# A change to a kernel

A Trainium2 kernel in raw Bass. Each change is traced through the code before it is run; then its result is given, and at the end why.

## The inputs

From the reference program:

~~~python
kernel_name = 'mk_gnn_resnorm_d1_gnn_r64_adf00f'
_drawn_inputs = setup_inputs
def setup_inputs(seed: int=0):
    np.random.seed(seed)
    _w = jnp.asarray
    def _rec_inputs():
        import jax
        import jax.numpy as jnp
        _gk = jax.random.key(seed)
        x = -0.0001006 + 1 * jax.random.normal(jax.random.fold_in(_gk, 1), (100000, 96), jnp.float32)
        src = jax.random.randint(jax.random.fold_in(_gk, 2), (50000,), 0, 100000, jnp.int32)
        dst = jnp.minimum((100000 * jax.random.uniform(jax.random.fold_in(_gk, 3), (50000,)) ** 2.0).astype(jnp.int32), 99999)
        _o = jnp.argsort(dst, stable=True)
        src = src[_o]
        dst = dst[_o]
        edge_attr_32 = 0.000196303 + 1.00016 * jax.random.normal(jax.random.fold_in(_gk, 11), (50000, 32), jnp.float32)
        return (x, src, dst, edge_attr_32)
    x, src, dst, edge_attr_32 = _rec_inputs()
    def _L0_gnn_setup():
        import jax, jax.numpy as jnp
        import numpy as np
        N, E = (50000, 12500)
        DIN = DOUT = 96
        DE = 32
        def _egnn_conv(x, src, dst, edge_attr, W_msg, W_edge, W_root, b):
            msg = x[src] @ W_msg + edge_attr @ W_edge
            agg = jax.ops.segment_max(msg, dst, num_segments=x.shape[0])
            agg = jnp.where(jnp.isneginf(agg), 0.0, agg)
            return agg + x @ W_root + b
        key = jax.random.key(seed)
        ks = jax.random.split(key, 10)
        rn = lambda k, sh, sc: jax.random.normal(k, sh, jnp.float32) * sc
        return {'X': rn(ks[0], (N, DIN), 1.0), 'edge_index': jax.random.randint(ks[1], (2, E), 0, N, jnp.int32), 'edge_attr': rn(ks[2], (E, DE), 1.0), 'W1_msg': rn(ks[3], (DIN, DOUT), DIN ** (-0.5)), 'W1_edge': rn(ks[4], (DE, DOUT), DE ** (-0.5)), 'W1_root': rn(ks[5], (DIN, DOUT), DIN ** (-0.5)), 'b1': jnp.zeros((DOUT,), jnp.float32), 'W2_msg': rn(ks[6], (DOUT, DOUT), DOUT ** (-0.5)), 'W2_edge': rn(ks[7], (DE, DOUT), DE ** (-0.5)), 'W2_root': rn(ks[8], (DOUT, DOUT), DOUT ** (-0.5)), 'b2': jnp.zeros((DOUT,), jnp.float32)}
    _L0_gnn_all = _L0_gnn_setup()
    _L0_gnn_in = {k: v for k, v in _L0_gnn_all.items() if k in ('W1_msg', 'W1_edge', 'W1_root', 'b1', 'W2_msg', 'W2_edge', 'W2_root', 'b2')}
    del _L0_gnn_all
    return {'x': x, 'src': src, 'dst': dst, 'edge_attr_32': edge_attr_32, 'L0_gnn_W1_msg': _L0_gnn_in['W1_msg'], 'L0_gnn_W1_edge': _L0_gnn_in['W1_edge'], 'L0_gnn_W1_root': _L0_gnn_in['W1_root'], 'L0_gnn_b1': _L0_gnn_in['b1'], 'L0_gnn_W2_msg': _L0_gnn_in['W2_msg'], 'L0_gnn_W2_edge': _L0_gnn_in['W2_edge'], 'L0_gnn_W2_root': _L0_gnn_in['W2_root'], 'L0_gnn_b2': _L0_gnn_in['b2']}
def setup_inputs(seed=0):
    import zlib
    import numpy as np
    out = dict(_drawn_inputs(seed))
    spreads = {'L0_gnn_b1': (0.0, 0.1), 'L0_gnn_b2': (0.0, 0.1)}
    factors = {}
    for name, (base, spread) in spreads.items():
        noise = np.random.default_rng([zlib.crc32(name.encode()), seed]).standard_normal(out[name].shape)
        drawn = base * np.exp(spread * noise) if base else spread * noise
        out[name] = jnp.asarray(drawn.astype(out[name].dtype))
    for name, factor in factors.items():
        out[name] = (out[name] * factor).astype(out[name].dtype)
    return out
~~~

## The kernel

This version passes the check below. Parts that the changes do not touch are left out, as marked.

~~~python
from contextlib import ExitStack
import concourse.bass as bass
from concourse import mybir
F32 = mybir.dt.float32
BF16 = mybir.dt.bfloat16
I32 = mybir.dt.int32
ALU = mybir.AluOpType
ACT = mybir.ActivationFunctionType
AX_X = mybir.AxisListType.X
P = 128
GROUP = 4
RI = 16
SB = P * RI
SPARE = 2 * SB
SLOPE = 0.01
EPS = 1e-5
BIG = 3.3895313892515355e38
DMA = 16
LAST = 6
META_STEPS = 21
NORM_STEPS = 3
BACK_STEP = 1
SCAN = GROUP * P
def gnn(nc, x, src, dst, edge_attr, weights, out):
    N, D = x.shape
    E, DE = edge_attr.shape
    K = D + DE
    NSB, E_LEFT = divmod(E, SB)
    NBL, N_LEFT = divmod(N, SB)
    EJ = 8
    EP, NP = E_LEFT // EJ, N_LEFT // RI
    assert K == P and EP * EJ == E_LEFT and NP * RI == N_LEFT and EP <= P and NP <= P
    assert NSB % 2 == 0 and NBL == 2 * NSB and NBL % LAST == 0
    HALF = RI // 2
    NG = RI // GROUP
    EG_LEFT = EJ // GROUP
    SB_USES = (NSB // 2 + 1, NSB // 2)
    EDGE_GROUPS = NSB * NG + EG_LEFT
    BLOCKS = NBL + 1
    MP = 125
    MC = E // MP
    assert MP * MC == E
    with ExitStack() as ctx:
        def sb(name, shape, dt):
            return ctx.enter_context(nc.sbuf_tensor(name, shape, dt))
        def psum(name, shape):
            return ctx.enter_context(nc.psum_tensor(name, shape, F32))
        def sem(name):
            return ctx.enter_context(nc.semaphore(name))
        def sems(name, n=2):
            return [sem(f"{name}{i}") for i in range(n)]
        root = [nc.dram_tensor(f"root{i}", (N + SPARE, D), F32, kind="Internal").ap() for i in range(2)]
        rows_to_dram = nc.dram_tensor("scatter_rows", (E,), I32, kind="Internal").ap()
        keep_dram = nc.dram_tensor("keep_row", (E,), BF16, kind="Internal").ap()
        needs_dram = nc.dram_tensor("needs_table", (BLOCKS, 2), I32, kind="Internal").ap()
# ... lines 56 to 64 left out
        src_now = sb("src_now", [P, 2, RI], I32)
        rows_now = sb("rows_now", [P, 2, RI], I32)
        stats = sb("stats", [P, RI, 6], F32)
        small = sb("small", [P, 2, 6, RI], F32)
        slopes = sb("slopes", [P, 1], F32)
        eps = sb("eps", [P, 1], F32)
        first = sb("first", [P, NSB + 1], I32)
        below = sb("below", [P, 2, NSB + 1], F32)
        share = sb("share", [P, 2, NSB + 1], F32)
        bound_i = sb("bound_i", [P, 1], I32)
        bound = sb("bound", [P, 1], F32)
        needs = sb("needs", [P, 2], I32)
        needs_f = sb("needs_f", [P, 2], F32)
        gathered = [shared[:, i * RI * K:(i + 1) * RI * K].rearrange("p (r k) -> p r k", k=K) for i in range(2)]
# ... lines 79 to 90 left out
        def meta(i, dt):
            a = flat[0:MP, meta_at - (i + 1) * MC:meta_at - i * MC]
            return a if dt is F32 else a.bitcast(dt)
        this_dst, next_dst, prev_dst, number = (meta(i, I32) for i in range(4))
# ... lines 95 to 105 left out
        preset, dst_in, meta_step, meta_out = sem("preset"), sem("dst_in"), sem("meta_step"), sem("meta_out")
        numbered, spare_zeroed = sem("numbered"), sem("spare_zeroed")
# ... lines 108 to 111 left out
        src_staged, rows_in, edges_turned = sems("src_staged"), sems("rows_in"), sems("edges_turned")
        attr_in, attr_placed = sem("attr_in"), sem("attr_placed")
        et_full, et_free, et_scaled = sems("et_full", NG - 1), sems("et_free"), sems("et_scaled")
        em_full, em_free = sem("em_full"), sem("em_free")
        keep_in, scan_part, scanned = sem("keep_in"), sem("scan_part"), sem("scanned")
        eb_full, eb_free = sem("eb_full"), sem("eb_free")
        pool_open = sem("pool_open")
        rows_staged = sems("rows_staged")
        staged, scattered = sems("staged"), [sems("scattered_a"), sems("scattered_b")]
        last_in, leaky_done = sems("last_in", 3), sem("leaky_done")
        y_full, y_free = sems("y_full", NG), [sems("y_free_a", NG), sems("y_free_b", NG)]
        vec_step, var_done, dev_done = sem("vec_step"), sem("var_done"), sem("dev_done")
        inverted, scaled = sem("inverted"), sem("scaled")
        out_stored = sems("out_stored")
        def blocks(a, width):
            return a[0:NBL * SB, :].rearrange("(b p r) d -> b p (r d)", p=P, r=width)
        def rows_left(a):
            return a[NBL * SB:N, :].rearrange("(p r) d -> p (r d)", r=RI)
# ... lines 130 to 138 left out
        dst_row = dst.rearrange("(a e) -> a e", a=1)
        LAYER_ROWS = ((NSB // 2 * RI + EJ) * DMA, NSB // 2 * RI * DMA)
        class Slot:
            def __init__(self, layer, it, odd):
                self.layer, self.odd, self.full = layer, odd, it is not None
                self.s = 2 * it + odd if self.full else NSB
                self.half = it if self.full else NSB // 2
                self.use = layer * SB_USES[odd] + self.half
                self.order = layer * (NSB + 1) + self.s
                self.ep, self.ej = (P, RI) if self.full else (EP, EJ)
                self.egroups = NG if self.full else EG_LEFT
                self.cols = self.ep * self.ej
                self.np = P if self.full else NP
                self.nblocks = 2 if self.full else 1
                self.ngroups = NG * self.nblocks
            def block(self, k):
                return 2 * self.s + k
            def block_use(self, k):
                return self.layer * (NSB + (1 if k == 0 else 0)) + self.s
            def ngroup_use(self, j):
                return self.layer * BLOCKS * (NG // 2) + self.block(j // NG) * (NG // 2) + (j % NG) // 2
            def root_use(self, j):
                return self.layer * BLOCKS + self.block(j // NG)
            def egroup_use(self, q):
                return self.layer * (EDGE_GROUPS // 2) + self.s * (NG // 2) + q // 2
            def egroup(self, q):
                return self.layer * EDGE_GROUPS + self.s * NG + q
            def rows(self):
                return self.layer * LAYER_ROWS[self.odd] + (self.half * RI + self.ej) * DMA
            def nodes_turned(self, j):
                if j % NG == NG - 1:
                    return block_turned[j // NG], self.block_use(j // NG) + 1
                return nt_full[j % NG], self.root_use(j) + 1
            def edges_turned(self, q):
                if q == self.egroups - 1:
                    return edges_turned[self.odd], self.use + 1
                return et_full[q], (self.order if q == 0 else self.layer * NSB + self.s) + 1
            def stages(self):
                if self.layer:
                    return SB_USES[self.odd] + (self.half + 1) * DMA
                return self.half + 1
            def scan_parts(self):
                return self.layer * (NSB * (NG - 1) + EG_LEFT - 1) + self.s * (NG - 1)
        def slots(body, eng, layer):
            for odd in range(2):
                body(Slot(layer, 0, odd))
            with eng.Fori(1, NSB // 2) as it:
                for odd in range(2):
                    body(Slot(layer, it, odd))
            body(Slot(layer, None, 0))
        def staggered(body, eng, layer):
            body(None, Slot(layer, 0, 0), None)
            body(Slot(layer, 0, 0), Slot(layer, 0, 1), None)
            body(Slot(layer, 0, 1), Slot(layer, 1, 0), Slot(layer, 0, 0))
            with eng.Fori(1, NSB // 2 - 1) as it:
                body(Slot(layer, it, 0), Slot(layer, it, 1), Slot(layer, it - 1, 1))
                body(Slot(layer, it, 1), Slot(layer, it + 1, 0), Slot(layer, it, 0))
            end = NSB // 2 - 1
            body(Slot(layer, end, 0), Slot(layer, end, 1), Slot(layer, end - 1, 1))
            body(Slot(layer, end, 1), Slot(layer, None, 0), Slot(layer, end, 0))
            body(Slot(layer, None, 0), None, Slot(layer, end, 1))
            body(None, None, Slot(layer, None, 0))
        def counts(t, n, back):
            groups = t.egroups if t else 0, n.ngroups if n else 0, back.egroups if back else 0
            return *groups, max(groups[0] + 1, groups[1] + 1, (BACK_STEP if t else 0) + groups[2])
        def stage(eng, t, copy):
            if isinstance(t.s, int) and t.s == 0:
                eng.wait_ge(block_turned[0], (t.layer + 1) * (NSB + 1))
                eng.wait_ge(block_turned[1], (t.layer + 1) * NSB)
            eng.wait_ge(eb_free, t.egroup(t.egroups))
            eng.wait_ge(scattered[t.layer][t.odd], t.half * RI * DMA)
            tiles = bass.ds(t.s * RI, t.ej)
            to, of = nodes_in[0:t.ep, t.odd, 0:t.ej * D], hold[0:t.ep, tiles, :].rearrange("p r d -> p (r d)")
            copy(to, of).then_inc(staged[t.odd], DMA if t.layer else 1)
        def root_to_sbuf(eng, t, j):
            bank, half = j % 2, (j % NG) // 2
            eng.wait_ge(no_full[bank], t.ngroup_use(j) + 1)
            if j % 2 == 0:
                eng.wait_ge(root_stored[half], DMA * t.root_use(j))
            at = slice((j % 2) * GROUP * D, (j % 2 + 1) * GROUP * D)
            to, of = root_out[0:t.np, half, at], no_ps[bank][0:t.np, 0:GROUP * D]
            return lambda copy: copy(to, of).then_inc(no_free[bank], 1)
        class Last:
            def __init__(self, it, k):
                it, k = it + k // LAST, k % LAST
                self.b = LAST * it + k
                self.use2, self.use3 = it * (LAST // 2) + k // 2, it * (LAST // 3) + k // 3
                self.k2, self.k3 = k % 2, k % 3
                self.full = not (isinstance(self.b, int) and self.b == NBL)
                self.n = P if self.full else NP
                self.there = not (isinstance(self.b, int) and self.b >= BLOCKS)
        def last_phase(eng, body):
            for k in range(LAST):
                body(0, k)
            with eng.Fori(1, NBL // LAST - 1) as it:
                for k in range(LAST):
                    body(it, k)
            for k in range(LAST + 1):
                body(NBL // LAST - 1, k)
        block = ctx.enter_context(nc.Block())
        @block.sync
        def _(sp):
            sp.dma_start(src_all[:, 0:NSB * RI].rearrange("p (s r) -> p s r", r=RI), src_full).then_inc(src_in, DMA)
            sp.wait_ge(preset, 1)
            sp.dma_start(src_all[0:EP, NSB * RI:NSB * RI + EJ], src_left).then_inc(src_in, DMA)
            for layer in range(2):
                w_msg, w_e, w_r, bias = weights[4 * layer:4 * layer + 4]
# ... lines 246 to 248 left out
                sp.dma_start(w_root[D:D + 1, layer, :], bias.rearrange("(a d) -> a d", a=1)).then_inc(weights_in, DMA)
            sp.dma_start(this_dst, dst.rearrange("(p c) -> p c", c=MC)).then_inc(dst_in, DMA)
            sp.wait_ge(preset, 3)
            last = (MP - 1) * MC
            sp.dma_start(next_dst[0:MP - 1, :], dst[1:last + 1].rearrange("(p c) -> p c", c=MC)).then_inc(dst_in, DMA)
            sp.dma_start(next_dst[MP - 1:MP, 0:MC - 1], dst_row[:, last + 1:E]).then_inc(dst_in, DMA)
            sp.dma_start(prev_dst[0:1, 1:MC], dst_row[:, 0:MC - 1]).then_inc(dst_in, DMA)
            sp.dma_start(prev_dst[1:MP, :], dst[MC - 1:E - 1].rearrange("(p c) -> p c", c=MC)).then_inc(dst_in, DMA)
            with nc.allow_non_contiguous_dma(reason="the first dst of each superblock"):
                sp.dma_start(first[0:BLOCKS, :], dst_row[:, 0:E:SB].to_broadcast([BLOCKS, NSB + 1])).then_inc(dst_in, DMA)
            sp.wait_ge(zeroed, 1)
            for layer in range(2):
                for i in range(SPARE // SB):
                    to = root[layer][N + i * SB:N + (i + 1) * SB, :].rearrange("(p r) d -> p (r d)", r=RI)
                    sp.dma_start(to, zero_rows).then_inc(spare_zeroed, DMA)
            sp.wait_ge(meta_step, META_STEPS)
            sp.dma_start(rows_to_dram.rearrange("(p c) -> p c", c=MC), target).then_inc(meta_out, DMA)
            sp.dma_start(keep_dram.rearrange("(p c) -> p c", c=MC), keep_all).then_inc(meta_out, DMA)
            sp.dma_start(needs_dram, needs[0:BLOCKS, :]).then_inc(meta_out, DMA)
            def loads(t):
                h = h_of[t.layer]
                for k in range(t.nblocks):
# ... lines 271 to 275 left out
                    if k == 0:
                        sp.wait_ge(attr_placed, t.order)
                        if t.full:
                            sp.dma_start(attr[:], attr_full[t.s]).then_inc(attr_in, DMA)
                        else:
                            sp.dma_start(attr[0:EP, 0:EJ * DE], attr_left).then_inc(attr_in, DMA)
            def load_rows(t):
                if t.layer:
                    stage(sp, t, sp.dma_start)
                sp.wait_ge(scattered[t.layer][t.odd], t.half * RI * DMA)
                if t.full:
                    sp.dma_start(rows_now[:, t.odd, :], to_full[t.s]).then_inc(rows_staged[t.odd], DMA)
                else:
                    sp.dma_start(rows_now[0:EP, t.odd, 0:EJ], to_left).then_inc(rows_staged[t.odd], DMA)
            for layer in range(2):
                slots(loads, sp, layer)
                slots(load_rows, sp, layer)
                if layer == 0:
                    for odd in range(2):
                        sp.wait_ge(scattered[0][odd], LAYER_ROWS[odd])
        @block.gpsimd
        def _(pool):
            nc.gpsimd.memset(ident[:], 0.0).then_inc(numbered, 1)
            pool.wait_ge(numbered, 1)
            nc.gpsimd.affine_select(out=ident[:], in_=ident[:], compare_op=ALU.not_equal, fill=1.0, base=0,
                                    pattern=[[-1, P]], channel_multiplier=1).then_inc(ident_done, 1)
            nc.gpsimd.iota(number, pattern=[[1, MC]], base=0, channel_multiplier=MC).then_inc(numbered, 1)
            nc.gpsimd.iota(bound_i[:], pattern=[[0, 1]], base=SB, channel_multiplier=SB).then_inc(numbered, 1)
            def gather(t):
                pool.wait_ge(src_staged[t.odd], t.layer * SB_USES[0] + t.half + 1)
                pool.wait_ge(edges_turned[t.odd], t.use)
                pool.sem_inc(pool_open, 1)
                for i in range(t.ej):
                    nc.gpsimd.indirect_dma_start(
                        out=gathered[t.odd][0:t.ep, i, 0:D], out_offset=None, in_=h_of[t.layer],
                        in_offset=bass.IndirectOffsetOnAxis(ap=src_now[0:t.ep, t.odd, i:i + 1], axis=0),
                    ).then_inc(rows_in[t.odd], DMA)
            def scatter(t):
                pool.wait_ge(staged[t.odd], t.stages())
                pool.wait_ge(rows_staged[t.odd], DMA * (t.use + 1))
                pool.sem_inc(pool_open, 1)
                for i in range(t.ej):
                    nc.gpsimd.indirect_dma_start(
                        out=root[t.layer],
                        out_offset=bass.IndirectOffsetOnAxis(ap=rows_now[0:t.ep, t.odd, i:i + 1], axis=0),
                        in_=nodes_in[0:t.ep, t.odd, i * D:(i + 1) * D], in_offset=None, compute_op=ALU.add,
                    ).then_inc(scattered[t.layer][t.odd], DMA)
            for layer in range(2):
                slots(gather, pool, layer)
                pool.wait_ge(spare_zeroed, 2 * (SPARE // SB) * DMA)
                for half in range(2):
                    pool.wait_ge(root_stored[half], (layer + 1) * BLOCKS * DMA)
                slots(scatter, pool, layer)
                for odd in range(2):
                    pool.wait_ge(scattered[layer][odd], LAYER_ROWS[odd])
        @block.tensor
        def _(pe):
            pe.wait_ge(ident_done, 1)
            pe.wait_ge(weights_in, 8 * DMA)
            pe.wait_ge(zeroed, 2)
            def turn_nodes(t, j):
                k, g, bank = j // NG, j % NG, j % 2
                if g == 0:
                    pe.wait_ge(block_in[k], DMA * (t.block_use(k) + 1))
                pe.wait_ge(nt_free[bank], t.ngroup_use(j))
                for i in range(GROUP):
                    at = (g * GROUP + i) * D
                    last = nc.tensor.transpose(nt_ps[bank][0:D, i * t.np:(i + 1) * t.np],
                                               nodes_in[0:t.np, k, at:at + D], ident[0:t.np, 0:t.np])
                last.then_inc(t.nodes_turned(j)[0], 1)
            def root_of(t, j):
                bank = j % 2
                pe.wait_ge(nt_free[bank], t.ngroup_use(j) + 1)
                pe.wait_ge(no_free[bank], t.ngroup_use(j))
                for i in range(GROUP):
                    last = nc.tensor.matmul(no_ps[bank][0:t.np, i * D:(i + 1) * D],
                                            nodes_t[0:D + 1, bank, i * t.np:(i + 1) * t.np],
                                            w_root[0:D + 1, t.layer, :], start=True, stop=True)
                last.then_inc(no_full[bank], 1)
            def turn_edges(t, q):
                bank = q % 2
                if q == 0:
                    pe.wait_ge(rows_in[t.odd], t.rows())
                    pe.wait_ge(attr_placed, t.order + 1)
                pe.wait_ge(et_free[bank], t.egroup_use(q))
                for i in range(GROUP):
                    last = nc.tensor.transpose(et_ps[bank][:, i * t.ep:(i + 1) * t.ep],
                                               gathered[t.odd][0:t.ep, q * GROUP + i, :], ident[0:t.ep, 0:t.ep])
                last.then_inc(t.edges_turned(q)[0], 1)
            def messages(t, q):
                bank = q % 2
                pe.wait_ge(et_free[bank], t.egroup_use(q) + 1)
                pe.wait_ge(em_free, t.egroup(q))
                ins = nc.tensor.matmul(em_ps[0:D, 0:GROUP * t.ep], w_edge[:, t.layer, :],
                                       edges_t[:, 0:GROUP * t.ep], start=True, stop=True)
                ins.then_inc(em_full, 1)
            def turn_back(t, q):
                pe.wait_ge(scanned, t.order + 1)
                pe.wait_ge(eb_free, t.egroup(q))
                for i in range(GROUP):
                    cols = msgs[t.odd][0:D, q * GROUP + i:t.cols:t.ej]
                    last = nc.tensor.transpose(eb_ps[0:t.ep, i * D:(i + 1) * D], cols, ident[0:D, 0:D])
                last.then_inc(eb_full, 1)
            def slot(t, n, back):
                egroups, ngroups, bgroups, steps = counts(t, n, back)
# ... lines 381 to 391 left out
                        turn_back(back, j - first_back)
            for layer in range(2):
                staggered(slot, pe, layer)
            pe.wait_ge(eb_free, 2 * EDGE_GROUPS)
            def add(it, k):
                t = Last(it, k)
                pe.wait_ge(leaky_done, t.b + 1)
                for g in range(NG):
                    pe.wait_ge(y_free[t.k2][g], t.use2)
                    cols = slice(g * GROUP * D, (g + 1) * GROUP * D)
                    y = y_ps[t.k2][g][0:t.n, 0:GROUP * D]
                    nc.tensor.matmul(y, ident[0:t.n, 0:t.n], last_x[t.k3][0:t.n, cols], start=True, stop=False)
                    nc.tensor.matmul(y, ident[0:t.n, 0:t.n], last_root[t.k3][0:t.n, cols], start=False,
                                     stop=True).then_inc(y_full[g], 1)
            last_phase(pe, add)
        @block.scalar
        def _(act):
            act.wait_ge(meta_out, 3 * DMA)
            def read_nodes(t, j):
                bank = j % 2
                act.wait_ge(*t.nodes_turned(j))
                act.wait_ge(no_full[bank], t.ngroup_use(j))
                cols = slice(0, GROUP * t.np)
                nc.scalar.activation(nodes_t[0:D, bank, cols], nt_ps[bank][0:D, cols], ACT.Copy,
                                     scale=SLOPE if t.layer else 1.0,
                                     ).then_inc((nt_scaled if t.layer else nt_free)[bank], 1)
            def read_edges(t, q):
                bank = q % 2
                act.wait_ge(*t.edges_turned(q))
                act.wait_ge(em_full, t.egroup(q))
                cols = slice(0, GROUP * t.ep)
                nc.scalar.activation(edges_t[:, cols], et_ps[bank][:, cols], ACT.Copy,
                                     scale=slopes[:, 0:1] if t.layer else 1.0,
                                     ).then_inc((et_scaled if t.layer else et_free)[bank], 1)
            def read_messages(t, q):
                act.wait_ge(em_full, t.egroup(q) + 1)
                if q == 0:
                    act.wait_ge(scanned, t.order)
                    view = keep_full[t.s] if t.full else keep_left
                    act.dma_start(keep[0:D, 0:t.cols], view.to_broadcast([D, t.cols])).then_inc(keep_in, DMA)
                to = msgs[t.odd][0:D, 0:t.cols].rearrange("d (p r) -> d p r", r=t.ej)[:, :, q * GROUP:(q + 1) * GROUP]
                nc.scalar.activation(to, em_ps[0:D, 0:GROUP * t.ep].rearrange("d (i p) -> d p i", i=GROUP),
                                     ACT.Copy).then_inc(em_free, 1)
            def read_root(t, j):
                root_to_sbuf(act, t, j)(nc.scalar.copy)
            def store_root(t, j):
                half = (j % NG) // 2
                act.wait_ge(no_free[0], t.ngroup_use(j - 1) + 1)
                act.wait_ge(no_free[1], t.ngroup_use(j) + 1)
                view = root[t.layer]
                at = slice(half * HALF * D, (half + 1) * HALF * D)
                if t.full:
                    to = blocks(view, RI)[t.block(j // NG)][:, at]
                else:
                    to = rows_left(view)[:, at]
                act.dma_start(to, root_out[0:t.np, half, :]).then_inc(root_stored[half], DMA)
            def slot(t, n, back):
                egroups, ngroups, bgroups, steps = counts(t, n, back)
# ... lines 450 to 460 left out
                            store_root(n, j - 2)
                    if t and j == 1:
                        store_root(t, t.ngroups - 1)
            for layer in range(2):
                staggered(slot, act, layer)
                if layer == 0:
                    slots(lambda t: stage(act, t, nc.scalar.copy), act, layer)
            act.wait_ge(eb_full, 2 * EDGE_GROUPS)
            def load(t, before=None):
                need = [act.value_load(needs_dram[bass.ds(t.b, 1), odd:odd + 1], min_val=1, max_val=LAYER_ROWS[odd])
                        for odd in range(2)]
                if before:
                    act.wait_ge(y_full[NG - 1], before.b + 1)
                for odd in range(2):
                    act.wait_ge(scattered[1][odd], need[odd])
                x_at = blocks(x, RI)[t.b] if t.full else rows_left(x)
                root_at = blocks(root[1], RI)[t.b] if t.full else rows_left(root[1])
                act.dma_start(last_root[t.k3][0:t.n, :], root_at).then_inc(last_in[t.k3], DMA)
                act.dma_start(last_x[t.k3][0:t.n, :], x_at).then_inc(last_in[t.k3], DMA)
            def deviation(t):
                act.wait_ge(var_done, t.b + 1)
                nc.scalar.activation(small[0:t.n, t.k2, 3, :], small[0:t.n, t.k2, 2, :], ACT.Sqrt,
                                     bias=eps[0:t.n, 0:1]).then_inc(dev_done, 1)
            def normalise(t, g):
                for i in range(GROUP):
                    r = g * GROUP + i
                    last = nc.scalar.activation(
                        last_out[t.k2][0:t.n, r * D:(r + 1) * D], y_ps[t.k2][g][0:t.n, i * D:(i + 1) * D],
                        ACT.Identity, bias=small[0:t.n, t.k2, 5, r:r + 1], scale=small[0:t.n, t.k2, 4, r:r + 1])
                last.then_inc(y_free[t.k2][g], 1)
            def finish(it, k):
                t, following, ahead = Last(it, k), Last(it, k + 1), Last(it, k + 4)
                act.wait_ge(scaled, t.b + 1)
                act.wait_ge(out_stored[t.k2], DMA * t.use2)
                for g in range(NG):
                    if g == NG - 1 and following.there:
                        deviation(following)
                    normalise(t, g)
                    if g == 0 and ahead.there:
                        load(ahead, following)
                act.wait_ge(y_free[t.k2][NG - 1], t.use2 + 1)
                out_at = blocks(out, RI)[t.b] if t.full else rows_left(out)
                act.dma_start(out_at, last_out[t.k2][0:t.n, :]).then_inc(out_stored[t.k2], DMA)
            for k in range(3):
                load(Last(0, k))
# ... lines 506 to 508 left out
            for k2 in range(2):
                act.wait_ge(out_stored[k2], DMA * ((BLOCKS + 1 - k2) // 2))
        @block.vector
        def _(dve):
# ... lines 513 to 519 left out
            nc.vector.memset(slopes[D:K, :], 1.0)
            nc.vector.memset(msgs[1][0:D, SB - 1:SB], -BIG).then_inc(zeroed, 1)
            def stage_src(s, odd, before):
                dve.wait_ge(rows_in[odd], before)
                nc.vector.tensor_copy(src_now[:, odd, :], src_all[:, bass.ds(s * RI, RI)]).then_inc(src_staged[odd], 1)
            def link(ins):
                link.n += 1
                ins.then_inc(meta_step, 1)
                dve.wait_ge(meta_step, link.n)
            link.n = 0
            def metadata():
                dve.wait_ge(dst_in, 6 * DMA)
                dve.wait_ge(numbered, 3)
                link(nc.vector.tensor_tensor(same_next, this_dst, next_dst, ALU.is_equal))
                link(nc.vector.tensor_scalar(number, number, SPARE - 1, None, ALU.bitwise_and))
                link(nc.vector.tensor_scalar(spare, number, float(N), None, ALU.add))
                link(nc.vector.tensor_tensor(step, spare, this_dst, ALU.subtract))
                link(nc.vector.tensor_tensor(step, step, same_next, ALU.mult))
                link(nc.vector.tensor_tensor(target, step, this_dst, ALU.add))
                link(nc.vector.tensor_tensor(same_prev, this_dst, prev_dst, ALU.is_equal))
                link(nc.vector.tensor_scalar(same_prev, same_prev, -0.5, 2.0, ALU.add, ALU.mult))
                link(nc.vector.tensor_scalar(keep_all, same_prev, BIG, None, ALU.mult))
                link(nc.vector.tensor_copy(bound[:], bound_i[:]))
                link(nc.vector.memset(share[:], 0.0))
                link(nc.vector.memset(share[:, 0, 0:NSB:2], float(RI * DMA)))
                link(nc.vector.memset(share[:, 1, 1:NSB:2], float(RI * DMA)))
                link(nc.vector.memset(share[:, 0, NSB:NSB + 1], float(EJ * DMA)))
                for odd in range(2):
                    link(nc.vector.tensor_scalar(below[0:BLOCKS, odd, :], first[0:BLOCKS, :], bound[0:BLOCKS, 0:1],
                                                 None, ALU.is_lt))
                    link(nc.vector.tensor_tensor(below[0:BLOCKS, odd, :], below[0:BLOCKS, odd, :],
                                                 share[0:BLOCKS, odd, :], ALU.mult))
                    link(nc.vector.tensor_reduce(needs_f[0:BLOCKS, odd:odd + 1], below[0:BLOCKS, odd, :], AX_X, ALU.add))
                link(nc.vector.tensor_scalar(needs[0:BLOCKS, :], needs_f[0:BLOCKS, :], 1.0, None, ALU.max))
                assert link.n == META_STEPS
            def place_attr(t):
                dve.wait_ge(attr_in, DMA * (t.order + 1))
                dve.wait_ge(edges_turned[t.odd], t.use)
                nc.vector.tensor_copy(gathered[t.odd][0:t.ep, 0:t.ej, D:K],
                                      attr[0:t.ep, 0:t.ej * DE].rearrange("p (r k) -> p r k", k=DE),
                                      ).then_inc(attr_placed, 1)
            def leaky_nodes(t, j):
                bank, cols = j % 2, slice(0, GROUP * t.np)
                dve.wait_ge(nt_scaled[bank], t.ngroup_use(j) - BLOCKS * (NG // 2) + 1)
                nc.vector.tensor_tensor(nodes_t[0:D, bank, cols], nt_ps[bank][0:D, cols], nodes_t[0:D, bank, cols],
                                        ALU.max).then_inc(nt_free[bank], 1)
            def leaky_edges(t, q):
                bank, cols = q % 2, slice(0, GROUP * t.ep)
                dve.wait_ge(et_scaled[bank], t.egroup_use(q) - EDGE_GROUPS // 2 + 1)
                nc.vector.tensor_tensor(edges_t[:, cols], et_ps[bank][:, cols], edges_t[:, cols],
                                        ALU.max).then_inc(et_free[bank], 1)
            def read_root(t, j):
                root_to_sbuf(dve, t, j)(nc.vector.tensor_copy)
# ... lines 573 to 585 left out
            def read_back(t, q):
                dve.wait_ge(eb_full, t.egroup(q) + 1)
                if t.full:
                    to = hold[:, bass.ds(t.s * RI + q * GROUP, GROUP), :]
                else:
                    to = hold[0:EP, NSB * RI + q * GROUP:NSB * RI + (q + 1) * GROUP, :]
                nc.vector.tensor_copy(to, eb_ps[0:t.ep, 0:GROUP * D].rearrange("p (r d) -> p r d", d=D)).then_inc(eb_free, 1)
            def slot(t, n, back):
# ... lines 594 to 598 left out
                for j in range(max(steps, egroups + 1 + scans)):
# ... lines 600 to 612 left out
                    if 0 <= j - egroups - 1 < scans:
                        scan(t, j - egroups - 1)
            dve.wait_ge(src_in, 2 * DMA)
            for layer in range(2):
                if layer == 0:
                    stage_src(0, 0, 0)
                    stage_src(1, 1, 0)
                    metadata()
                    dve.wait_ge(meta_out, 3 * DMA)
                    dve.wait_ge(spare_zeroed, 2 * (SPARE // SB) * DMA)
                else:
                    stage_src(0, 0, LAYER_ROWS[0])
                    stage_src(1, 1, LAYER_ROWS[1])
                staggered(slot, dve, layer)
            def leaky(t):
                dve.wait_ge(last_in[t.k3], 2 * DMA * (t.use3 + 1))
                r = last_root[t.k3][0:t.n, :]
                nc.vector.scalar_tensor_tensor(r, r, SLOPE, r, ALU.mult, ALU.max).then_inc(leaky_done, 1)
            def moments(it, k):
                t, ahead = Last(it, k), Last(it, k + 2)
                mean, diff, var, dev, inv, shift = (small[0:t.n, t.k2, i, :] for i in range(6))
                def step_done(ins, i):
                    ins.then_inc(vec_step, 1)
                    dve.wait_ge(vec_step, t.b * NORM_STEPS + i + 1)
                for g in range(NG):
                    dve.wait_ge(y_full[g], t.b + 1)
                    for i in range(GROUP):
                        last = nc.vector.bn_stats(stats[0:t.n, g * GROUP + i, :],
                                                  y_ps[t.k2][g][0:t.n, i * D:(i + 1) * D])
                step_done(last, 0)
                even, odd = stats[0:t.n, :, 1], stats[0:t.n, :, 4]
                if not (isinstance(t.b, int) and t.b < 2):
                    dve.wait_ge(y_free[t.k2][NG - 1], t.use2)
                nc.vector.tensor_tensor(diff, even, odd, ALU.subtract)
                nc.vector.tensor_tensor(mean, even, odd, ALU.add)
                step_done(nc.vector.tensor_tensor(var, stats[0:t.n, :, 2], stats[0:t.n, :, 5], ALU.add), 1)
                step_done(nc.vector.scalar_tensor_tensor(diff, diff, 0.25, diff, ALU.mult, ALU.mult), 2)
                nc.vector.scalar_tensor_tensor(var, var, 1.0 / D, diff, ALU.mult, ALU.add).then_inc(var_done, 1)
                if ahead.there:
                    leaky(ahead)
                dve.wait_ge(dev_done, t.b + 1)
                nc.vector.reciprocal(inv, dev).then_inc(inverted, 1)
                dve.wait_ge(inverted, t.b + 1)
                nc.vector.scalar_tensor_tensor(shift, mean, -0.5, inv, ALU.mult, ALU.mult).then_inc(scaled, 1)
            dve.wait_ge(eb_free, 2 * EDGE_GROUPS)
            leaky(Last(0, 0))
            leaky(Last(0, 1))
            last_phase(dve, moments)
_WEIGHTS = [f"L0_gnn_{w}" for w in ("W1_msg", "W1_edge", "W1_root", "b1", "W2_msg", "W2_edge", "W2_root", "b2")]
_INS = ["x", "src", "dst", "edge_attr_32"] + _WEIGHTS
def kernel(**inputs):
# ... lines 664 to 669 left out
    for name in _INS:
        a = _np.ascontiguousarray(inputs[name])
        arrays[f"in_{name}_dram"] = a
        args.append(nc.dram_tensor(f"in_{name}_dram", a.shape, _mybir.dt.from_np(a.dtype), kind="ExternalInput").ap())
    shape = inputs["x"].shape
    out = nc.dram_tensor("out_0_dram", tuple(shape), _mybir.dt.float32, kind="ExternalOutput").ap()
# ... lines 676 to 679 left out
~~~

## The check

Each version is built for the chip and then run in the instruction-level simulator with its race detector on. The run must end, and the outputs must be finite and agree with the reference within bounds. A version can fail by a data race, a semaphore race, a deadlock, NaN or inf, wrong values, a read of memory that it has not written, or a refusal by the build. The simulator fills memory that was never written with NaN and refuses most reads of bytes that still belong to an earlier tile. The race detector takes semaphore waits and drains, with what follows from them, as order. Queue order serves between TensorE's matmuls and transposes, except in the row-tile case below; on another engine it does not order a compute instruction's write after an earlier compute instruction's read, whatever the distance. It also counts as data races, when nothing orders them, two engines on one PSUM bank and 32-partition quadrant, reads included; two matmuls from different row tiles of one tiling mode into one bank and quadrant; and two Pool instructions in which different Q7 cores both read or both write the same 16 partitions, the cores being counted from each operand's start partition. A wait on an engine's compute instruction covers its earlier compute instructions. Most reads of SBUF or PSUM bytes last written under another tensor's name are refused, padding included.

## Change 1, to the kernel above

~~~diff
--- before.py
+++ after.py
@@ -17,7 +17,7 @@
 BIG = 3.3895313892515355e38
 DMA = 16
 LAST = 6
-META_STEPS = 21
+META_STEPS = 22
 NORM_STEPS = 3
 BACK_STEP = 1
 SCAN = GROUP * P
@@ -68,8 +68,8 @@
         small = sb("small", [P, 2, 6, RI], F32)
         slopes = sb("slopes", [P, 1], F32)
         eps = sb("eps", [P, 1], F32)
-        first = sb("first", [P, NSB + 1], I32)
-        below = sb("below", [P, 2, NSB + 1], F32)
+        ends = sb("ends", [P, NSB + 1], I32)
+        reach = sb("reach", [P, 2, NSB + 1], F32)
         share = sb("share", [P, 2, NSB + 1], F32)
         bound_i = sb("bound_i", [P, 1], I32)
         bound = sb("bound", [P, 1], F32)
@@ -115,7 +115,7 @@
         em_full, em_free = sem("em_full"), sem("em_free")
         keep_in, scan_part, scanned = sem("keep_in"), sem("scan_part"), sem("scanned")
         eb_full, eb_free = sem("eb_full"), sem("eb_free")
-        pool_open = sem("pool_open")
+        pool_open, stage_open = sem("pool_open"), sem("stage_open")
         rows_staged = sems("rows_staged")
         staged, scattered = sems("staged"), [sems("scattered_a"), sems("scattered_b")]
         last_in, leaky_done = sems("last_in", 3), sem("leaky_done")
@@ -173,10 +173,6 @@
                 if q == self.egroups - 1:
                     return edges_turned[self.odd], self.use + 1
                 return et_full[q], (self.order if q == 0 else self.layer * NSB + self.s) + 1
-            def stages(self):
-                if self.layer:
-                    return SB_USES[self.odd] + (self.half + 1) * DMA
-                return self.half + 1
             def scan_parts(self):
                 return self.layer * (NSB * (NG - 1) + EG_LEFT - 1) + self.s * (NG - 1)
         def slots(body, eng, layer):
@@ -186,6 +182,27 @@
                 for odd in range(2):
                     body(Slot(layer, it, odd))
             body(Slot(layer, None, 0))
+        class Turn:
+            def __init__(self, layer, it, odd):
+                self.layer, self.half, self.odd = layer, it, odd
+                number = 2 * it + odd
+                self.first = isinstance(number, int) and number == 0
+                self.full = not (isinstance(number, int) and number == (0 if layer else NSB))
+                self.s = NSB - number if layer else number
+                self.use = layer * SB_USES[odd] + it
+                self.ep, self.ej = (P, RI) if self.full else (EP, EJ)
+                self.before = 0 if isinstance(it, int) and it == 0 else it * RI * DMA
+                if layer and not odd and not self.first:
+                    self.before = self.before - (RI - EJ) * DMA
+                self.held = EDGE_GROUPS * (layer + 1) if layer or not self.full else (self.s + 1) * NG
+                self.staged = SB_USES[odd] + (it + 1) * DMA if layer else it + 1
+        def turns(body, eng, layer):
+            for odd in range(2):
+                body(Turn(layer, 0, odd))
+            with eng.Fori(1, NSB // 2) as it:
+                for odd in range(2):
+                    body(Turn(layer, it, odd))
+            body(Turn(layer, NSB // 2, 0))
         def staggered(body, eng, layer):
             body(None, Slot(layer, 0, 0), None)
             body(Slot(layer, 0, 0), Slot(layer, 0, 1), None)
@@ -202,11 +219,13 @@
             groups = t.egroups if t else 0, n.ngroups if n else 0, back.egroups if back else 0
             return *groups, max(groups[0] + 1, groups[1] + 1, (BACK_STEP if t else 0) + groups[2])
         def stage(eng, t, copy):
-            if isinstance(t.s, int) and t.s == 0:
+            if t.first:
                 eng.wait_ge(block_turned[0], (t.layer + 1) * (NSB + 1))
                 eng.wait_ge(block_turned[1], (t.layer + 1) * NSB)
-            eng.wait_ge(eb_free, t.egroup(t.egroups))
-            eng.wait_ge(scattered[t.layer][t.odd], t.half * RI * DMA)
+            eng.wait_ge(scattered[t.layer][t.odd], t.before)
+            eng.wait_ge(eb_free, t.held)
+            if t.layer:
+                eng.sem_inc(stage_open, 1)
             tiles = bass.ds(t.s * RI, t.ej)
             to, of = nodes_in[0:t.ep, t.odd, 0:t.ej * D], hold[0:t.ep, tiles, :].rearrange("p r d -> p (r d)")
             copy(to, of).then_inc(staged[t.odd], DMA if t.layer else 1)
@@ -221,12 +240,13 @@
         class Last:
             def __init__(self, it, k):
                 it, k = it + k // LAST, k % LAST
-                self.b = LAST * it + k
+                self.c = LAST * it + k
+                self.b = NBL - self.c
                 self.use2, self.use3 = it * (LAST // 2) + k // 2, it * (LAST // 3) + k // 3
                 self.k2, self.k3 = k % 2, k % 3
-                self.full = not (isinstance(self.b, int) and self.b == NBL)
+                self.full = not (isinstance(self.c, int) and self.c == 0)
                 self.n = P if self.full else NP
-                self.there = not (isinstance(self.b, int) and self.b >= BLOCKS)
+                self.there = not (isinstance(self.c, int) and self.c >= BLOCKS)
         def last_phase(eng, body):
             for k in range(LAST):
                 body(0, k)
@@ -254,8 +274,9 @@
             sp.dma_start(next_dst[MP - 1:MP, 0:MC - 1], dst_row[:, last + 1:E]).then_inc(dst_in, DMA)
             sp.dma_start(prev_dst[0:1, 1:MC], dst_row[:, 0:MC - 1]).then_inc(dst_in, DMA)
             sp.dma_start(prev_dst[1:MP, :], dst[MC - 1:E - 1].rearrange("(p c) -> p c", c=MC)).then_inc(dst_in, DMA)
-            with nc.allow_non_contiguous_dma(reason="the first dst of each superblock"):
-                sp.dma_start(first[0:BLOCKS, :], dst_row[:, 0:E:SB].to_broadcast([BLOCKS, NSB + 1])).then_inc(dst_in, DMA)
+            with nc.allow_non_contiguous_dma(reason="the last dst of each superblock"):
+                sp.dma_start(ends[0:BLOCKS, 0:NSB],
+                             dst_row[:, SB - 1:E:SB].to_broadcast([BLOCKS, NSB])).then_inc(dst_in, DMA)
             sp.wait_ge(zeroed, 1)
             for layer in range(2):
                 for i in range(SPARE // SB):
@@ -282,14 +303,15 @@
             def load_rows(t):
                 if t.layer:
                     stage(sp, t, sp.dma_start)
-                sp.wait_ge(scattered[t.layer][t.odd], t.half * RI * DMA)
+                else:
+                    sp.wait_ge(scattered[t.layer][t.odd], t.before)
                 if t.full:
                     sp.dma_start(rows_now[:, t.odd, :], to_full[t.s]).then_inc(rows_staged[t.odd], DMA)
                 else:
                     sp.dma_start(rows_now[0:EP, t.odd, 0:EJ], to_left).then_inc(rows_staged[t.odd], DMA)
             for layer in range(2):
                 slots(loads, sp, layer)
-                slots(load_rows, sp, layer)
+                turns(load_rows, sp, layer)
                 if layer == 0:
                     for odd in range(2):
                         sp.wait_ge(scattered[0][odd], LAYER_ROWS[odd])
@@ -300,7 +322,7 @@
             nc.gpsimd.affine_select(out=ident[:], in_=ident[:], compare_op=ALU.not_equal, fill=1.0, base=0,
                                     pattern=[[-1, P]], channel_multiplier=1).then_inc(ident_done, 1)
             nc.gpsimd.iota(number, pattern=[[1, MC]], base=0, channel_multiplier=MC).then_inc(numbered, 1)
-            nc.gpsimd.iota(bound_i[:], pattern=[[0, 1]], base=SB, channel_multiplier=SB).then_inc(numbered, 1)
+            nc.gpsimd.iota(bound_i[:], pattern=[[0, 1]], base=NBL * SB, channel_multiplier=-SB).then_inc(numbered, 1)
             def gather(t):
                 pool.wait_ge(src_staged[t.odd], t.layer * SB_USES[0] + t.half + 1)
                 pool.wait_ge(edges_turned[t.odd], t.use)
@@ -311,7 +333,7 @@
                         in_offset=bass.IndirectOffsetOnAxis(ap=src_now[0:t.ep, t.odd, i:i + 1], axis=0),
                     ).then_inc(rows_in[t.odd], DMA)
             def scatter(t):
-                pool.wait_ge(staged[t.odd], t.stages())
+                pool.wait_ge(staged[t.odd], t.staged)
                 pool.wait_ge(rows_staged[t.odd], DMA * (t.use + 1))
                 pool.sem_inc(pool_open, 1)
                 for i in range(t.ej):
@@ -325,7 +347,7 @@
                 pool.wait_ge(spare_zeroed, 2 * (SPARE // SB) * DMA)
                 for half in range(2):
                     pool.wait_ge(root_stored[half], (layer + 1) * BLOCKS * DMA)
-                slots(scatter, pool, layer)
+                turns(scatter, pool, layer)
                 for odd in range(2):
                     pool.wait_ge(scattered[layer][odd], LAYER_ROWS[odd])
         @block.tensor
@@ -395,7 +417,7 @@
             pe.wait_ge(eb_free, 2 * EDGE_GROUPS)
             def add(it, k):
                 t = Last(it, k)
-                pe.wait_ge(leaky_done, t.b + 1)
+                pe.wait_ge(leaky_done, t.c + 1)
                 for g in range(NG):
                     pe.wait_ge(y_free[t.k2][g], t.use2)
                     cols = slice(g * GROUP * D, (g + 1) * GROUP * D)
@@ -464,13 +486,13 @@
             for layer in range(2):
                 staggered(slot, act, layer)
                 if layer == 0:
-                    slots(lambda t: stage(act, t, nc.scalar.copy), act, layer)
+                    turns(lambda t: stage(act, t, nc.scalar.copy), act, layer)
             act.wait_ge(eb_full, 2 * EDGE_GROUPS)
             def load(t, before=None):
-                need = [act.value_load(needs_dram[bass.ds(t.b, 1), odd:odd + 1], min_val=1, max_val=LAYER_ROWS[odd])
+                need = [act.value_load(needs_dram[bass.ds(t.c, 1), odd:odd + 1], min_val=1, max_val=LAYER_ROWS[odd])
                         for odd in range(2)]
                 if before:
-                    act.wait_ge(y_full[NG - 1], before.b + 1)
+                    act.wait_ge(y_full[NG - 1], before.c + 1)
                 for odd in range(2):
                     act.wait_ge(scattered[1][odd], need[odd])
                 x_at = blocks(x, RI)[t.b] if t.full else rows_left(x)
@@ -478,7 +500,7 @@
                 act.dma_start(last_root[t.k3][0:t.n, :], root_at).then_inc(last_in[t.k3], DMA)
                 act.dma_start(last_x[t.k3][0:t.n, :], x_at).then_inc(last_in[t.k3], DMA)
             def deviation(t):
-                act.wait_ge(var_done, t.b + 1)
+                act.wait_ge(var_done, t.c + 1)
                 nc.scalar.activation(small[0:t.n, t.k2, 3, :], small[0:t.n, t.k2, 2, :], ACT.Sqrt,
                                      bias=eps[0:t.n, 0:1]).then_inc(dev_done, 1)
             def normalise(t, g):
@@ -490,7 +512,7 @@
                 last.then_inc(y_free[t.k2][g], 1)
             def finish(it, k):
                 t, following, ahead = Last(it, k), Last(it, k + 1), Last(it, k + 4)
-                act.wait_ge(scaled, t.b + 1)
+                act.wait_ge(scaled, t.c + 1)
                 act.wait_ge(out_stored[t.k2], DMA * t.use2)
                 for g in range(NG):
                     if g == NG - 1 and following.there:
@@ -539,18 +561,19 @@
                 link(nc.vector.tensor_tensor(same_prev, this_dst, prev_dst, ALU.is_equal))
                 link(nc.vector.tensor_scalar(same_prev, same_prev, -0.5, 2.0, ALU.add, ALU.mult))
                 link(nc.vector.tensor_scalar(keep_all, same_prev, BIG, None, ALU.mult))
+                link(nc.vector.memset(ends[:, NSB - 1:], N))
                 link(nc.vector.tensor_copy(bound[:], bound_i[:]))
                 link(nc.vector.memset(share[:], 0.0))
                 link(nc.vector.memset(share[:, 0, 0:NSB:2], float(RI * DMA)))
                 link(nc.vector.memset(share[:, 1, 1:NSB:2], float(RI * DMA)))
                 link(nc.vector.memset(share[:, 0, NSB:NSB + 1], float(EJ * DMA)))
                 for odd in range(2):
-                    link(nc.vector.tensor_scalar(below[0:BLOCKS, odd, :], first[0:BLOCKS, :], bound[0:BLOCKS, 0:1],
-                                                 None, ALU.is_lt))
-                    link(nc.vector.tensor_tensor(below[0:BLOCKS, odd, :], below[0:BLOCKS, odd, :],
+                    link(nc.vector.tensor_scalar(reach[0:BLOCKS, odd, :], ends[0:BLOCKS, :], bound[0:BLOCKS, 0:1],
+                                                 None, ALU.is_ge))
+                    link(nc.vector.tensor_tensor(reach[0:BLOCKS, odd, :], reach[0:BLOCKS, odd, :],
                                                  share[0:BLOCKS, odd, :], ALU.mult))
-                    link(nc.vector.tensor_reduce(needs_f[0:BLOCKS, odd:odd + 1], below[0:BLOCKS, odd, :], AX_X, ALU.add))
-                link(nc.vector.tensor_scalar(needs[0:BLOCKS, :], needs_f[0:BLOCKS, :], 1.0, None, ALU.max))
+                    link(nc.vector.tensor_reduce(needs_f[0:BLOCKS, odd:odd + 1], reach[0:BLOCKS, odd, :], AX_X, ALU.add))
+                link(nc.vector.tensor_copy(needs[0:BLOCKS, :], needs_f[0:BLOCKS, :]))
                 assert link.n == META_STEPS
             def place_attr(t):
                 dve.wait_ge(attr_in, DMA * (t.order + 1))
@@ -633,15 +656,15 @@
                 mean, diff, var, dev, inv, shift = (small[0:t.n, t.k2, i, :] for i in range(6))
                 def step_done(ins, i):
                     ins.then_inc(vec_step, 1)
-                    dve.wait_ge(vec_step, t.b * NORM_STEPS + i + 1)
+                    dve.wait_ge(vec_step, t.c * NORM_STEPS + i + 1)
                 for g in range(NG):
-                    dve.wait_ge(y_full[g], t.b + 1)
+                    dve.wait_ge(y_full[g], t.c + 1)
                     for i in range(GROUP):
                         last = nc.vector.bn_stats(stats[0:t.n, g * GROUP + i, :],
                                                   y_ps[t.k2][g][0:t.n, i * D:(i + 1) * D])
                 step_done(last, 0)
                 even, odd = stats[0:t.n, :, 1], stats[0:t.n, :, 4]
-                if not (isinstance(t.b, int) and t.b < 2):
+                if not (isinstance(t.c, int) and t.c < 2):
                     dve.wait_ge(y_free[t.k2][NG - 1], t.use2)
                 nc.vector.tensor_tensor(diff, even, odd, ALU.subtract)
                 nc.vector.tensor_tensor(mean, even, odd, ALU.add)
@@ -650,9 +673,9 @@
                 nc.vector.scalar_tensor_tensor(var, var, 1.0 / D, diff, ALU.mult, ALU.add).then_inc(var_done, 1)
                 if ahead.there:
                     leaky(ahead)
-                dve.wait_ge(dev_done, t.b + 1)
+                dve.wait_ge(dev_done, t.c + 1)
                 nc.vector.reciprocal(inv, dev).then_inc(inverted, 1)
-                dve.wait_ge(inverted, t.b + 1)
+                dve.wait_ge(inverted, t.c + 1)
                 nc.vector.scalar_tensor_tensor(shift, mean, -0.5, inv, ALU.mult, ALU.mult).then_inc(scaled, 1)
             dve.wait_ge(eb_free, 2 * EDGE_GROUPS)
             leaky(Last(0, 0))
~~~

### Trace

1. Hunks in order.
- `META_STEPS` 21 → 22.
- `first`, `below` become `ends`, `reach`, same shapes.
- New semaphore `stage_open`.
- `Slot.stages` removed.
- New `Turn`/`turns`: layer 1 visits `s = NSB - number`; counts `before`, `held`, `staged`.
- `stage`: waits use `t.first`, `t.before`, `t.held`; `sem_inc(stage_open)` in layer 1.
- `Last`: counter `c`, block `b = NBL - c`, the short block at `c = 0`.
- SP DMA of `dst_row[:, SB - 1:E:SB]` into `ends[:, 0:NSB]`.
- `load_rows`: the `scattered` wait only in layer 0; `turns`.
- `bound_i` iota: base `NBL * SB`, multiplier `-SB`.
- `scatter` waits on `t.staged`; `turns`.
- PE, ACT and DVE last-phase waits use `c`; `needs_dram` is indexed by `c`.
- `metadata`: `memset(ends[:, NSB - 1:], N)`, `is_ge`, and the final `max` with 1.0 becomes `tensor_copy`.

2. Constants. SB = 2048, NSB = 24, E_LEFT = 848, EP = 106, NBL = 48, NP = 106, BLOCKS = 49, NG = 4, EG_LEFT = 2, EDGE_GROUPS = 98, SB_USES = (13, 12), LAYER_ROWS = (3200, 3072).

3. Link count. Nine links, the new memset, five more, six in the loop and one at the end make 22. This equals `META_STEPS`, so the assert holds and SP's wait is reachable. `dst_in` still receives six DMAs, matching `6 * DMA`.

4. `ends`. The slice 2047:50000:2048 has indices 2047 … 49151, 24 elements, matching `[49, 24]`. The memset covers columns 23 and 24 on all partitions, so every byte of `ends[0:49, :]` is written before `is_ge`. Does the memset race the DMA on column 23? `dve.wait_ge(dst_in, 6 * DMA)` is the full total of all six DMAs and precedes it; `link` orders it before the read. Column 23 therefore holds N = 100000 instead of dst[49151].

5. Effect of column 23 = N. bound[c] = 98304 − 2048c, the first row of block b = 48 − c; `reach[c, ·, s]` is 1 where ends[s] ≥ bound[c]. Superblock 23 (odd, share 256) now counts for every c. With dst = 100000·u², dst[49151] is about 100000·0.983² ≈ 96600, below 98304. With the true value, `needs[0, 1]` would be 0; with N it is 256, inside `min_val=1`. Column 24 gives `needs[c, 0]` ≥ 128. So both entries are at least 128 without the removed `max`. For c ≥ 1, bound ≤ 96256 and superblock 23 is counted either way. At c = 48, bound = 0 and the needs are 12·256 + 128 = 3200 and 3072, equal to `max_val`. The overwrite only lengthens the wait at c = 0, to a reachable value.

6. Layer 1 order of scatters. number 0 → s = 24 (short, odd 0, 8 DMAs, 128); number 1 → s = 23 (odd 1); number 2 → s = 22 (odd 0); number 24 → s = 0. NSB is even, so the parity of s equals `odd`, agreeing with `share`. Sorted dst makes the superblocks with ends[s] ≥ bound a suffix in s, which is a prefix of this order on each semaphore. Every superblock with a dst in block b has ends[s] ≥ 2048b, so it is counted. The need values are 128 + 256m on `scattered[1][0]` and 256m on `scattered[1][1]`.

7. Can a later turn's increments fill such a count? Pool issues turn (it, odd) after `staged[odd] >= t.staged`; SP issues that staging DMA after `scattered[1][odd] >= t.before`. For odd 0: before = 0, 128, 384, …, 2944 at it = 12, and 2944 + 256 = 3200. For odd 1: 0, 256, …, 2816, total 3072. Each `before` is the full total issued so far, so only one turn per semaphore is in flight, and each need lies on such a boundary. The Trainium skill, "DMA: Bandwidth & Descriptors", warns that shared counts mislead with two DMAs in flight; a wait on the whole issued total is not exposed to that.

8. Concurrent accumulates. Turns of opposite parity can be in flight together. Real targets are unique, since only the last edge of a run goes to `this_dst`. Spare rows are N + (number & 4095), 4096 rows; parity fixes the half if the views `to_full`/`to_left` (left out) keep edge order, and same-parity turns are serialised by step 7. Loads of block b read rows of `root[1]` that later turns do not name, their dst being below 2048b and the spare rows at or above N.

9. `staged`, `rows_staged`. Layer 0 gives `it + 1`, 13 at it = 12, as `stages` did. Layer 1 gives 13 + 16(it+1) and 12 + 16(it+1): first 29 and 28, last 221 and 204. `rows_staged` wait is 16(use+1) with use = 13 + it or 12 + it; SP issues one DMA per turn in the same order. The writes to `rows_now` and `nodes_in[odd]` in layer 1 follow the `before` wait inside `stage`, which replaces the removed one; at it = 0 they follow SP's waits on `scattered[0]` and, at the first turn, `block_turned` ≥ 50 and 48.

10. `held`. Layer 0: (s+1)·4 for full turns, 98 for the short one, equal to the old `egroup(egroups)`. Layer 1: 196 for all, the final `eb_free` value. Does it deadlock? SP has issued all layer 1 `loads` before; DVE's `read_back` needs neither staging nor layer 1 scatters, and `hold` is indexed by s over all superblocks. The bodies of `slot`, `scan` and `loads` are partly left out. `sem_inc(stage_open)` has no waiter in the printed lines, so no wait can be met wrongly. `bass.ds((24 − number)·16, ej)` spans 384 (8 tiles) down to 0.

11. Last phase. c runs 0–5, 6–41 in the loop, 42–48; b runs 48 to 0. `full` is false only at c = 0, where `rows_left` and n = 106 apply; in the loop b = 48 − c is a register expression between 42 and 7, and `ahead` reaches c = 45, b = 3. All printed counters (`leaky_done`, `y_full`, `var_done`, `dev_done`, `inverted`, `scaled`, `vec_step`) use c, rising by one per block. `out_stored` totals are 25 and 24 uses, matching even and odd c. Buffers first written on 106 partitions at c = 0 are written on all 128 before each later read: `last_x`, `last_root` by DMA, `y_ps` by a `start=True` matmul, `stats` and `small` by DVE, `last_out` by `normalise`. Lines 506–508, with the rest of ACT's prologue, are left out and untouched.

12. Earlier overlap. `load` at c = 0 writes `last_root`/`last_x` after `eb_full` ≥ 196 and scatters of s = 24 and 23, which follow `eb_free` ≥ 196. That is later than before relative to the edge phase. The aliasing of these buffers is left out; scatters still use `nodes_in`, concurrently in both versions.

13. Weighing. No fault follows from the printed lines. The memset that starts one column early looks like a slip, but it keeps `needs[0, 1]` above the lower bound. The riskiest access is ACT's read of `root[1]` while scatters continue, closed by `act.wait_ge(scattered[1][odd], need[odd])` with the boundaries of steps 6 and 7. Residual risk lies in the descending register expressions and the omitted lines. The forecast is a pass.

Verdict before the run: it passes the check (chance of passing: 80 in 100).

### Result

The version passed the check.

## Why change 1 passed

A near version failed with a semaphore race:

~~~text
SemaphoreRace: Activation (I-5027) waits for semaphore $157 scattered_b1 >= 1, which can be met by Pool (I-1113) (incremented it to 16) and also by Pool (I-1149) (incremented it to 208): on hardware the wait may pass after either.
~~~

From that version to this one:

~~~diff
--- before.py
+++ after.py
@@ -116,5 +116,5 @@
         keep_in, scan_part, scanned = sem("keep_in"), sem("scan_part"), sem("scanned")
         eb_full, eb_free = sem("eb_full"), sem("eb_free")
-        pool_open = sem("pool_open")
+        pool_open, stage_open = sem("pool_open"), sem("stage_open")
         rows_staged = sems("rows_staged")
         staged, scattered = sems("staged"), [sems("scattered_a"), sems("scattered_b")]
@@ -223,6 +223,8 @@
                 eng.wait_ge(block_turned[0], (t.layer + 1) * (NSB + 1))
                 eng.wait_ge(block_turned[1], (t.layer + 1) * NSB)
+            eng.wait_ge(scattered[t.layer][t.odd], t.before)
             eng.wait_ge(eb_free, t.held)
-            eng.wait_ge(scattered[t.layer][t.odd], t.before)
+            if t.layer:
+                eng.sem_inc(stage_open, 1)
             tiles = bass.ds(t.s * RI, t.ej)
             to, of = nodes_in[0:t.ep, t.odd, 0:t.ej * D], hold[0:t.ep, tiles, :].rearrange("p r d -> p (r d)")
@@ -302,5 +304,6 @@
                 if t.layer:
                     stage(sp, t, sp.dma_start)
-                sp.wait_ge(scattered[t.layer][t.odd], t.before)
+                else:
+                    sp.wait_ge(scattered[t.layer][t.odd], t.before)
                 if t.full:
                     sp.dma_start(rows_now[:, t.odd, :], to_full[t.s]).then_inc(rows_staged[t.odd], DMA)
@@ -559,5 +562,5 @@
                 link(nc.vector.tensor_scalar(same_prev, same_prev, -0.5, 2.0, ALU.add, ALU.mult))
                 link(nc.vector.tensor_scalar(keep_all, same_prev, BIG, None, ALU.mult))
-                link(nc.vector.memset(ends[:, NSB:], N))
+                link(nc.vector.memset(ends[:, NSB - 1:], N))
                 link(nc.vector.tensor_copy(bound[:], bound_i[:]))
                 link(nc.vector.memset(share[:], 0.0))
@@ -571,5 +574,5 @@
                                                  share[0:BLOCKS, odd, :], ALU.mult))
                     link(nc.vector.tensor_reduce(needs_f[0:BLOCKS, odd:odd + 1], reach[0:BLOCKS, odd, :], AX_X, ALU.add))
-                link(nc.vector.tensor_scalar(needs[0:BLOCKS, :], needs_f[0:BLOCKS, :], 1.0, None, ALU.max))
+                link(nc.vector.tensor_copy(needs[0:BLOCKS, :], needs_f[0:BLOCKS, :]))
                 assert link.n == META_STEPS
             def place_attr(t):
~~~

The exposed place is `act.wait_ge(scattered[1][odd], need[odd])`, whose value is read from `needs_dram`. The rule comes from the message: a wait is refused when it can also be met through an increment that it did not count and that is ordered neither after the wait nor after the increments counted. Each scatter DMA adds 16, and the DMAs of a turn (16, or 8 in the short one) are in flight together, so a need is sound only at a whole-turn total: 128 + 256m on even turns, 256m on odd ones.

In the near version `memset(ends[:, NSB:], N)` left column 23 at dst[49151], about 96600, below bound[0] = 48·2048 = 98304. No odd superblock counted for c = 0, the sum was 0, and `ALU.max` with 1.0 made it 1. That is the message's "scattered_b1 >= 1", which any completion of the first odd turn can meet.

`memset(ends[:, NSB - 1:], N)` counts superblock 23 for every c, so that need is 256, and `Turn.before` holds the next odd turn back until 256 is reached. With both entries at least 128, `tensor_copy` stays within `min_val=1`.

The original kernel has the same clamp and wait. There ascending order likely kept it idle: dst[2048] is about 168, below the first bound of 2048, so its needs began at 256 or more. The pass is a simulator result and settles nothing about the chip.

The trace in hindsight. Step 11 is loose in two details: row 3 of `small` is written by ACT in `deviation`, not by DVE, and `vec_step` rises by three per block. Step 5 decided it: it computed `needs[0, 1]` as 0 with the true column 23 and 256 with N. It credited the memset with clearing `min_val=1` and said it "only lengthens the wait"; it did not name the race that a clamped 1 causes, though step 7 states the boundary rule. Step 8 rested on the left-out `to_full`/`to_left` views, step 10 on `slot`, `scan` and `loads`, step 11 on ACT's prologue, step 12 on unseen aliasing. The pass settles these and the descending register expressions, for these inputs in the simulator.

To carry over. When a wait value on a DMA semaphore is computed from data and the visiting order is reversed, work out the first entries by hand. Each must equal a total beyond which every further increment is ordered after the wait or after the increments counted, and a clamp to 1 is not such a total.
